# A change to a kernel

A Trainium2 kernel in raw Bass. Each change is traced through the code before it is run; then its result is given, and at the end why.

## The inputs

The reference program's inputs, by name, type and shape:

~~~text
x: float32 [4, 256, 256]
fside_BxSxS_0: float32 [4, 256, 256]
cond_512: float32 [4, 64]
L0_cond_w: float32 [256]
L0_cond_u: float32 [256]
L0_attn_W: float32 [256, 256]
L0_attn_g1: float32 [16]
L0_attn_g2: float32 [16]
L0_attn_g3: float32 [16]
L0_cond2_w: float32 [256]
L0_cond2_u: float32 [256]
L0_ffn_weight: bfloat16 [256, 256]
L0_ffn_bias: bfloat16 [256]
L1_cond_w: float32 [256]
L1_cond_u: float32 [256]
L1_attn_w_q: float32 [256, 256]
L1_attn_w_k: float32 [256, 256]
L1_attn_w_v: float32 [256, 256]
L1_attn_w_o: float32 [256, 256]
L1_cond2_w: float32 [256]
L1_cond2_u: float32 [256]
L1_ffn_w1: float32 [1024, 256]
L1_ffn_w2: float32 [256, 1024]
~~~

## The kernel

This version passes the check below. Parts that the changes do not touch are left out, as marked.

~~~python
from contextlib import ExitStack
import numpy as np
import concourse.bass as bass
from concourse import mybir
ALU = mybir.AluOpType
ACT = mybir.ActivationFunctionType
AX = mybir.AxisListType.X
F32 = mybir.dt.float32
BF16 = mybir.dt.bfloat16
F16 = mybir.dt.float16
UP = 1024.0
FP8 = mybir.dt.float8e4
P = 128
B, T, C = 4, 256, 256
HALF = C // P
TT = T // P
SEG = HALF * T
N = B * SEG
H, D = 16, 16
SLOT = 32
CH = 4
PAIRS = H // 2
LAYERS = 4
HID = 4 * C
EXP30 = float(np.exp(np.float32(30.0)))
ROUND = 12582912.0
EPS_RMS = float(np.finfo(np.float32).eps)
EPS_Q8 = 1e-6
EPS_BIT = 1e-5
BLOCKED = -1e30
QSCALE = float(D) ** -0.5
LOADS = ["ld_k0", "ld_k1", "ld_k2", "ld_k3", "ld_x0", "ld_x1", "ld_x2", "ld_x3", "ld_vec", "ld_cond",
         "ld_ident", "ld_gains", "ld_gcol", "ld_attn0", "ld_ffn0", "ld_attn1", "ld_rope", "ld_w1", "ld_w2"]
STEPS = [
    "cond_sum", "cond_tanh", "decay_exp", "ek_raw", "ekv_done", "decay_ready", "decay_edge", "prep_done",
    "pool_chain", "dve_chain", "act_chain", "pads_set",
    "m_done", "mv_done", "scan_done", "den_early", "num_early", "mid_added0", "mid_added1", "mid_added2", "back_added0", "back_added1",
    "back_added2", "ln_done", "rec_done", "gate_ready",
    "tanh_done", "a_done", "x_done",
    "proj0_done", "sq0_done", "ss0_done", "rs0_done", "k0_done", "v0_done", "ktr0_done", "kT0_done", "qT0_done",
    "gains_done", "ln_bias","qk0_done", "e0_done", "sums_done", "pv0_done", "y0_done", "ytr0_done", "yT0_done",
    "out0_done", "vcols_done", "rows0_done", "turned0_done",
    "amax_done", "w8max_done", "w8bc_done", "w8_done", "xmax_done", "xbc_done", "xq8_done", "ffn0_done", "y8_done",
# ... lines 44 to 50 stand in the diff
def build(nc, xT_d, kT_d, vec_d, cond_d, gains_d, gcol_d, attn0_d, ffn0_d, bias0_d, attn1_d, w1_d, w2_d,
          ident_d, rope_d, out_d):
    ctx = ExitStack()
    with ctx:
        def sb(name, shape, dt=F32):
            return ctx.enter_context(nc.sbuf_tensor(name, shape, dt))
        S = {n: ctx.enter_context(nc.semaphore(n)) for n in LOADS + STEPS}
        xT = sb("xT", [P, N])
        kT = sb("kT", [P, N])
        sg = sb("sg", [P, N])
        ek = sb("ek", [P, N])
        vf = sb("vf", [P, N])
        ekv = sb("ekv", [P, N])
        G = [sb(f"G{l}", [P, N]) for l in range(LAYERS)]
        RING = 3
        DT = [sb(f"DT{i}", [P, SEG + 8]) for i in range(2)]
        mid = sb("mid", [P, RING, 2, SEG])
        fwd = sb("fwd", [P, RING, 2, SEG])
        bwd = sb("bwd", [P, RING, 2, SEG])
        halfs = sb("halfs", [P, 2 * CH * T])
# ... lines 71 to 81 left out
        ones = sb("ones", [P, P])
# ... lines 83 to 111 left out
        wsc = cond[:, 2, 16:24]
# ... lines 113 to 120 left out
        bfv = halfs[:].bitcast(BF16).rearrange("p (n c t) -> p n c t", n=4, c=CH)
        qTb = [bfv[:, 0], bfv[:, 1]]
        kTb = [bfv[:, 2], bfv[:, 3]]
# ... lines 124 to 144 stand in the diff
        hqT = [kT[:, HID + i * HID // 2:HID + (i + 1) * HID // 2].bitcast(BF16) for i in range(2)]
        PS = ctx.enter_context(nc.psum_tensor("PS", [P, 4, 512], F32))
        PM = ctx.enter_context(nc.psum_tensor("PM", [P, 2, 512], F32))
        PO = ctx.enter_context(nc.psum_tensor("PO", [P, 2, 512], F32))
        def seg(b, lo=0, n=SEG):
            return slice(b * SEG + lo, b * SEG + lo + n)
        def wkv_at(n):
            return n // B, n % B, n % RING
        EARLY = 2
        WKV0 = {4 * i: EARLY + i for i in range(PAIRS)}
        WKV1 = {-18: 10, -12: 11, -6: 12, -2: 13, 2: 14, 5: 15}
        def steps0(p, lag):
            return [n for at, n in WKV0.items() if at + lag == p]
        def steps1(p, lag):
# ... lines 159 to 164 stand in the diff
            return vt[:, buf, row, :]
# ... lines 166 to 171 stand in the diff
        AT_K = (-13, -9, 3, 11)
        TILES = B * TT
# ... lines 174 to 192 left out
        def due(slots, p):
            return [i for i, at in enumerate(slots) if at == p]
# ... lines 195 to 198 left out
        def _(sp):
            for b in range(B):
                sp.dma_start(kT[:, seg(b)], kT_d[:, seg(b)]).then_inc(S[f"ld_k{b}"], 16)
                if b == 0:
                    sp.dma_start(cond[:], cond_d.partition_broadcast(P)).then_inc(S["ld_cond"], 16)
                    sp.dma_start(vec[:], vec_d).then_inc(S["ld_vec"], 16)
            for b in range(B):
                sp.dma_start(xT[:, seg(b)], xT_d[:, seg(b)]).then_inc(S[f"ld_x{b}"], 16)
            sp.dma_start(w0[:], attn0_d).then_inc(S["ld_attn0"], 16)
            sp.dma_start(ident[:], ident_d).then_inc(S["ld_ident"], 16)
            sp.dma_start(gains[:], gains_d.partition_broadcast(P)).then_inc(S["ld_gains"], 16)
            sp.dma_start(gcol[:], gcol_d).then_inc(S["ld_gcol"], 16)
# ... lines 211 to 222 stand in the diff
            for i in range(2):
                sp.wait_ge(S[f"stored{i}"], 16 * B * TT // 2)
        @block.gpsimd
        def _(pool):
            count = [0]
            def link(ins):
                count[0] += 1
                ins.then_inc(S["pool_chain"], 1)
                pool.wait_ge(S["pool_chain"], count[0])
            def wkv(n):
# ... lines 233 to 242 stand in the diff
                    pool.wait_ge(S["pv0_done"], CH * (b - 1))
                nc.gpsimd.tensor_tensor(vt[:, b % 2, :, 0:D], kp[:, b % 2, 0:TT * H, 0:D],
                                        gains[:, 2, None, :].broadcast_to([P, TT * H, D]),
                                        ALU.mult).then_inc(S["v0_done"], 1)
            nc.gpsimd.memset(lnmin[:], 2.0 ** -60).then_inc(S["ln_bias"], 1)
            nc.gpsimd.memset(epsc[:], EPS_RMS).then_inc(S["pads_set"], 1)
            for i in range(2):
                nc.gpsimd.memset(DT[i][:, 0:SEG + 1:T], 0.0).then_inc(S["decay_edge"], 1)
            pool.wait_ge(S["cond_tanh"], 1)
            nc.gpsimd.tensor_scalar(fb[:], cth[:], 0.05, 0.45, ALU.mult, ALU.add).then_inc(S["decay_ready"], 1)
            link(nc.gpsimd.tensor_scalar(dtf[:], cth[:], 0.25, 0.75, ALU.mult, ALU.add))
            pool.wait_ge(S["decay_exp"], 2)
            for l in range(LAYERS):
                nc.gpsimd.tensor_tensor(dec[:, l], dw[:, l, None, :].broadcast_to([P, B, HALF]),
                                        dtf[:, :, None].broadcast_to([P, B, HALF]),
                                        ALU.mult).then_inc(S["decay_ready"], 1)
            nc.gpsimd.memset(kp[:, 0], 0.0).then_inc(S["pads_set"], 1)
            nc.gpsimd.memset(kp[:, 1], 0.0).then_inc(S["pads_set"], 1)
            nc.gpsimd.memset(ones[:], 1.0).then_inc(S["pads_set"], 1)
# ... lines 262 to 292 left out
        def _(act):
            nc.scalar.preload_act_table_set("exp_and_others")
            def tanh(s, b):
                if s == 0:
                    act.wait_ge(S[f"ld_x{b}"], 16)
                else:
                    act.wait_ge(S["x_done"], B * (s - 1) + b + 1)
# ... lines 300 to 303 left out
                if s == 3:
                    act.wait_ge(S["vproj_done"], b + 1)
# ... lines 306 to 317 stand in the diff
                if n >= 2:
                    act.wait_ge(S["scan_done"], 4 * (n - 1))
                nc.scalar.activation(DT[n % 2][:, 0:SEG].rearrange("p (h t) -> p h t", t=T)[:, :, 1:T],
                                     dec[:, l, b, :, None].broadcast_to([P, HALF, T - 1]),
                                     ACT.Copy).then_inc(S["prep_done"], 1)
            def wkv(n):
                l, b, r = wkv_at(n)
                if n < EARLY:
                    act.wait_ge(S["den_early"], n + 1)
                else:
                    act.wait_ge(S[f"back_added{r}"], added(n))
                nc.scalar.activation(fwd[:, r, 0], fwd[:, r, 0], ACT.Ln, bias=lnmin[:]).then_inc(S["ln_done"], 1)
                act.wait_ge(S["ln_done"], n + 1)
                nc.scalar.activation(fwd[:, r, 0], fwd[:, r, 0], ACT.Exp, scale=-1.0).then_inc(S["rec_done"], 1)
            for b in range(B):
                act.wait_ge(S[f"ld_k{b}"], 16)
                nc.scalar.activation(ek[:, seg(b)], kT[:, seg(b)], ACT.Exp).then_inc(S["ek_raw"], 1)
                if b == 0:
                    act.wait_ge(S["ld_vec"], 16)
                    nc.scalar.activation(ew[:], vec[:, 0], ACT.Exp).then_inc(S["decay_exp"], 1)
                    act.wait_ge(S["decay_exp"], 1)
                    nc.scalar.activation(dw[:], ew[:], ACT.Exp, scale=-1.0).then_inc(S["decay_exp"], 1)
                    act.wait_ge(S["cond_sum"], 1)
                    nc.scalar.activation(cth[:], csum[:], ACT.Tanh, scale=0.5).then_inc(S["cond_tanh"], 1)
# ... lines 342 to 350 left out
            def rms(b):
# ... lines 352 to 354 left out
                act.wait_ge(S["pads_set"], 2)
                nc.scalar.activation(sq, PM[:, 0, :], ACT.Square).then_inc(S["sq0_done"], 1)
# ... lines 357 to 359 left out
                act.wait_ge(S["pads_set"], 3)
                nc.scalar.activation(rs[:], ss[:], ACT.Ln, scale=1.0 / D, bias=epsc[:]).then_inc(S["rs0_done"], 1)
                act.wait_ge(S["rs0_done"], 2 * b + 1)
                nc.scalar.activation(rs[:], rs[:], ACT.Exp, scale=-0.5).then_inc(S["rs0_done"], 1)
            def kT_copy(b):
# ... lines 365 to 368 left out
                nc.scalar.activation(khigh[b % 2], rows, ACT.Copy).then_inc(S["kT0_done"], 1)
                nc.scalar.activation(qhigh[b % 2], rows, ACT.Copy, scale=gq[:]).then_inc(S["kT0_done"], 1)
            def yT_copy(b, turned, used, done):
# ... lines 372 to 374 left out
                nc.scalar.activation(yT[:], PM[:, 1, :].rearrange("p (h t) -> p h t", h=HALF),
                                     ACT.Copy).then_inc(S[done], 1)
            def rows_copy(q, ready, used, done):
                act.wait_ge(S[ready], q + 1)
# ... lines 379 to 390 stand in the diff
                    prepare(n)
                if p < B * PAIRS:
# ... lines 393 to 395 left out
                    if p % 2 == 0:
                        nc.scalar.activation(E[:, p % 4], PS[:, 2 * (p % 2):2 * (p % 2) + 2, :], ACT.Exp,
                                             bias=negc[:], scale=escale[:]).then_inc(S["e0_done"], 1)
                    else:
# ... lines 400 to 402 left out
                        for i in range(2):
                            for v in range(TT):
                                nc.scalar.activation(E[:, p % 4, i, v * T:(v + 1) * T], PS[:, 2 + i, v * T:(v + 1) * T],
                                                     ACT.Exp, bias=negc[:], scale=escale[:],
                                                     accum_out=rsum[:, q % 2, 2 + i, v:v + 1]).then_inc(S["e0_done"], 1)
# ... lines 408 to 419 left out
            for b in range(B):
                act.wait_ge(S["ffn0_done"], b + 1)
                nc.scalar.activation(y8[:, b], PS[:, b, :], ACT.Copy, scale=sc8[:, 5:6]).then_inc(S["y8_done"], 1)
                if b >= 1:
                    tanh(2, b - 1)
# ... lines 425 to 435 stand in the diff
                    act.wait_ge(S["ffn1_done"], t - 1)
                nc.scalar.activation(hqT[t % 2], PO[:, 0, :].bitcast(BF16), ACT.Copy,
                                     bias=-128.0).then_inc(S["hqT_done"], 1)
            def square(t):
# ... lines 440 to 444 left out
                nc.scalar.activation(hsq[t], hrelu[t], ACT.Square).then_inc(S["sqr_done"], 1)
            def x3_copy(b):
                act.wait_ge(S["tok_done"], b + 1)
                nc.scalar.activation(x3tok[b], PM[:, 1, :].rearrange("p (u c) -> p u c", u=TT),
                                     ACT.Copy).then_inc(S["x3_done"], 1)
            for p in SLOTS1:
# ... lines 451 to 467 left out
                if 0 <= p < B * PAIRS:
                    if p >= 4:
                        act.wait_ge(S["pv1_done"], (p - 4) // 2 + 1)
                    for i in range(2):
                        act.wait_ge(S["s1_done"], 2 * p + i + 1)
                        nc.scalar.activation(E[:, p % 4, i, 0:384], PS[:, i, 0:384], ACT.Exp,
                                             scale=QSCALE).then_inc(S["e1_done"], 1)
                if p % 2 == 0 and 0 <= p // 2 - 2 < B * CH:
                    rows_copy(p // 2 - 2, "pv1_done", "turned1_done", "rows1_done")
                for bb in due(AT_V, p):
# ... lines 478 to 482 left out
                    nc.scalar.activation(vt[:, bb % 3, :, 0:D], PM[:, 0, :].rearrange("p (h d) -> p h d", d=D),
                                         ACT.Copy).then_inc(S["v1_done"], 1)
                for bb in due(AT_Q, p):
# ... lines 486 to 488 left out
                    nc.scalar.activation(qTb[bb % 2], PM[:].rearrange("p k (c t) -> p (k c) t", t=T),
                                         ACT.Copy).then_inc(S["qTb_done"], 1)
                for bb in due(AT_K, p):
# ... lines 492 to 496 left out
                    nc.scalar.activation(kTb[bb % 2], PM[:].rearrange("p k (c t) -> p (k c) t", t=T),
                                         ACT.Copy).then_inc(S["kTb_done"], 1)
                    nc.scalar.activation(kT1[bb % 3][:], PM[:].rearrange("p k (c t) -> p (k c) t", t=T),
                                         ACT.Copy).then_inc(S["kT1_done"], 1)
                if j == 5 and 0 <= b + 1 < B:
                    bb = b + 1
                    act.wait_ge(S["qre_done"], bb + 1)
                    if bb >= 2:
# ... lines 505 to 512 stand in the diff
            def link(ins):
                count[0] += 1
                ins.then_inc(S["dve_chain"], 1)
                dve.wait_ge(S["dve_chain"], count[0])
            def gate(n):
                l, b, r = wkv_at(n)
                dve.wait_ge(S["rec_done"], n + 1)
                if n < EARLY:
                    dve.wait_ge(S["num_early"], n + 1)
                nc.vector.scalar_tensor_tensor(G[l][:, seg(b)], fwd[:, r, 0], 1e8, fwd[:, r, 1], ALU.min,
                                               ALU.mult).then_inc(S["gate_ready"], 1)
            def inputs(n):
                l, b, r = wkv_at(n)
                if l == 0:
                    dve.wait_ge(S["ek_raw"], b + 1)
                    dve.wait_ge(S["decay_ready"], 1)
                    link(nc.vector.tensor_scalar(vf[:, seg(b)], kT[:, seg(b)], fb[:, b:b + 1], None, ALU.mult))
                    link(nc.vector.tensor_scalar(ek[:, seg(b)], ek[:, seg(b)], EXP30, None, ALU.min))
# ... lines 531 to 540 stand in the diff
            def ahead(n, i):
                l, b, r = wkv_at(n)
                src = (ek, ekv)[i]
                nc.vector.tensor_tensor_scan(fwd[:, r, i], DT[n % 2][:, 0:SEG], src[:, seg(b)], 0.0, ALU.mult,
                                             ALU.add).then_inc(S["scan_done"], 1)
# ... lines 546 to 560 stand in the diff
                for n in steps(p, 1):
                    for i in range(2):
                        ahead(n, i)
# ... lines 564 to 566 left out
            def gated(s, b):
                dve.wait_ge(S["tanh_done"], B * s + b + 1)
                dve.wait_ge(S["gate_ready"], B * s + b + 1)
                nc.vector.scalar_tensor_tensor(sg[:, seg(b)], sg[:, seg(b)], 1.0, G[s][:, seg(b)], ALU.add,
                                               ALU.mult).then_inc(S["a_done"], 1)
            def normed(b):
                dve.wait_ge(S["sq0_done"], b + 1)
                nc.vector.tensor_reduce(ss[:], sq.rearrange("p (h d) -> p h d", d=D), AX, ALU.add).then_inc(S["ss0_done"], 1)
                dve.wait_ge(S["rs0_done"], 2 * b + 2)
                dve.wait_ge(S["pads_set"], 3)
# ... lines 577 to 585 left out
            def low_parts(b):
                dve.wait_ge(S["kT0_done"], 2 * b + 2)
                rows = PM[:].rearrange("p k (c t) -> p (k c) t", t=T)
                nc.vector.scalar_tensor_tensor(khl[b % 2], khigh[b % 2], gcol[:, 2:3], rows, ALU.mult,
                                               ALU.add).then_inc(S["qT0_done"], 1)
                nc.vector.scalar_tensor_tensor(qlow[b % 2], rows, gq[:], qhigh[b % 2], ALU.mult,
                                               ALU.subtract).then_inc(S["qT0_done"], 1)
            def residual(done, n, s, b):
                dve.wait_ge(S[done], n)
                nc.vector.tensor_tensor(xT[:, seg(b)], PM[:, 1, :], xT[:, seg(b)], ALU.add).then_inc(S["x_done"], 1)
            dve.wait_ge(S["ld_cond"], 16)
            nc.vector.tensor_reduce(csum[:], cond[:], AX, ALU.add).then_inc(S["cond_sum"], 1)
# ... lines 598 to 614 left out
            link(nc.vector.reciprocal(gq[:], gmax[:]))
            link(nc.vector.tensor_scalar(gq[:], gq[:], gcol[:, 0:1], gcol[:, 1:2], ALU.mult, ALU.mult))
            nc.vector.tensor_scalar(gains[:, 2], gains[:, 2], 1 / UP, None, ALU.mult).then_inc(S["gains_done"], 1)
# ... lines 618 to 621 left out
            summed(1, 0, "den_early")
            ahead(1, 1)
            behind(1, 1)
# ... lines 625 to 630 stand in the diff
                ins = nc.vector.tensor_reduce(rsum[:, q % 2, 0:2, :],
                                              E[:, p % 4].rearrange("p i (v t) -> p i v t", v=TT), AX, ALU.add)
                ins.then_inc(S["sums_done"], 1)
            def v_over_sums(q):
# ... lines 635 to 637 left out
                link(nc.vector.reciprocal(rrec[:, q % 4], rsum[:, q % 2]))
# ... lines 639 to 641 left out
                nc.vector.tensor_tensor(rows[:, :, :, D:2 * D], rows[:, :, :, 0:D],
                                        rrec[:, q % 4].rearrange("p g v -> p v g")[:, :, :, None]
                                        .broadcast_to([P, TT, 4, D]), ALU.mult).then_inc(S["vcols_done"], 1)
            def group_out(q):
# ... lines 646 to 655 left out
                nc.vector.tensor_tensor(ytok[:, :, c * 64:(c + 1) * 64].rearrange("p u (g d) -> p u g d", g=4),
                                        rows[:, :, :, D:2 * D], ytmp[:], ALU.add).then_inc(S["y0_done"], 1)
            def gated_max(b):
                gated(1, b)
                dve.wait_ge(S["a_done"], B + b + 1)
                link(nc.vector.tensor_reduce(pm[:, b:b + 1], sg[:, seg(b)], AX, ALU.max, apply_absolute_value=True))
            def weight8():
                dve.wait_ge(S["w8bc_done"], 1)
                link(nc.vector.tensor_reduce(sc8[:, 2:3], PM[:, 0, 0:P], AX, ALU.max))
                link(nc.vector.tensor_scalar(sc8[:, 2:3], sc8[:, 2:3], EPS_Q8, None, ALU.max))
                link(nc.vector.reciprocal(sc8[:, 6:7], sc8[:, 2:3]))
                nc.vector.tensor_scalar(w8q[:], w8[:], sc8[:, 6:7], None, ALU.mult,
# ... lines 668 to 673 stand in the diff
                    weight8()
                if B * PAIRS + 5 <= p < 2 * B + B * PAIRS:
# ... lines 676 to 691 left out
                if p == 2:
# ... lines 693 to 695 left out
                    nc.vector.tensor_reduce(sc8[:, 0:1], w8[:].rearrange("p h c -> p (h c)"), AX, ALU.max,
                                            apply_absolute_value=True).then_inc(S["w8max_done"], 1)
            gated_max(B - 1)
            nc.vector.tensor_reduce(sc8[:, 1:2], pm[:], AX, ALU.max).then_inc(S["xmax_done"], 1)
# ... lines 700 to 704 left out
            for b in range(B):
                nc.vector.tensor_scalar(xq8[:, seg(b)], sg[:, seg(b)], sc8[:, 7:8], None,
                                        ALU.mult, saturate=False).then_inc(S["xq8_done"], 1)
            for b in range(B):
# ... lines 709 to 712 left out
                nc.vector.tensor_tensor(xT[:, seg(b)], xT[:, seg(b)], y8[:, b], ALU.add).then_inc(S["x_done"], 1)
                if 1 <= b <= 2:
                    gated(2, b - 1)
            def rotary(b, u):
# ... lines 717 to 726 left out
                nc.vector.tensor_tensor(rot2[u][:, :, hd:D], ps[:, :, 0:hd],
                                        rope[:, u, 1, None, hd:D].broadcast_to([P, rows, hd]),
                                        ALU.mult).then_inc(S["rope_done"], 1)
                dve.wait_ge(S["rope_done"], TT * b + u + 1)
                dve.wait_ge(S["padq_done"], b + 1)
                for n in range(2):
                    nc.vector.tensor_tensor(kp[:, b % 2, (n * TT + u) * H:(n * TT + u + 1) * H, 0:D],
                                            rot1[u][:, n * H:(n + 1) * H, :], rot2[u][:, n * H:(n + 1) * H, :],
                                            ALU.add).then_inc(S["qkp_done"], 1)
            def negmax(n):
# ... lines 737 to 740 left out
                for u, (lo, hi) in enumerate(((0, P), (P, 3 * P))):
                    at0 = max_bank(n)
                    nc.vector.tensor_reduce(kp[:, b % 2, u * H + 2 * j:u * H + 2 * j + 2, D], PS[:, at0:at0 + 2, lo:hi], AX,
                                            ALU.max, negate=True).then_inc(S["negmax_done"], 1)
            def heads_out(q):
# ... lines 746 to 748 left out
                link(nc.vector.reciprocal(rrec[:, q % 4].rearrange("p g u -> p u g"), rows[:, :, :, D]))
                if b >= 1 and c == 0:
                    dve.wait_ge(S["ytr1_done"], b)
                nc.vector.tensor_tensor(ytok[:, :, c * 64:(c + 1) * 64].rearrange("p u (g d) -> p u g d", g=4),
# ... lines 753 to 774 stand in the diff
                    dve.wait_ge(S["xqtr_done"], b - 1)
                dve.wait_ge(S["tok_done"], b + 1)
                a = PM[:, 0, :].rearrange("p (u c) -> p u c", u=TT)
                link(nc.vector.tensor_reduce(f[:, 0], a, AX, ALU.max, apply_absolute_value=True))
                link(nc.vector.tensor_scalar(f[:, 1], f[:, 0], EPS_BIT, None, ALU.max))
# ... lines 780 to 788 stand in the diff
            def xqT_copy(b):
                dve.wait_ge(S["xqtr_done"], b + 1)
                nc.vector.tensor_copy(xqT[b].rearrange("p u k t -> p (u k t)"),
                                      PM[:, 0, 0:SEG // 2].bitcast(BF16)).then_inc(S["xqT_done"], 1)
            def relu(t):
# ... lines 794 to 801 left out
                nc.vector.tensor_scalar(hrelu[t], PS[:, at0:at0 + 2, :], 0.0, None, ALU.max,
                                        ALU.max, accum_out=f[:, 6, u:u + 1]).then_inc(S["relu_done"], 1)
# ... lines 804 to 812 left out
            def hidden_q(t):
# ... lines 814 to 817 left out
                nc.vector.tensor_scalar(hqb[t % 4], hsq[t], fs[:, b, 10, u:u + 1], 128.0, ALU.mult,
                                        ALU.add).then_inc(S["hq_done"], 1)
            def final(t):
                b, u = divmod(t, TT)
                dve.wait_ge(S["ffn1_done"], t + 1)
                dve.wait_ge(S["x3_done"], b + 1)
                if t >= 2:
                    dve.wait_ge(S[f"stored{t % 2}"], 16 * (t // 2))
                nc.vector.scalar_tensor_tensor(otile[:, t % 2], PO[:, 1, u * C:(u + 1) * C], fs[:, b, 11, u:u + 1], x3tok[b][:, u],
                                               ALU.mult, ALU.add).then_inc(S["res_done"], 1)
# ... lines 828 to 830 left out
            for p in SLOTS1:
# ... lines 832 to 846 left out
                for t in due(HIDDEN_Q, p):
                    hidden_q(t)
                for t in due(FINAL, p):
# ... lines 850 to 852 left out
                for bb in due(AT_QK, p):
                    if bb == 0:
# ... lines 855 to 870 stand in the diff
        @block.tensor
        def _(pe):
            def project0(b):
# ... lines 874 to 876 left out
                else:
                    pe.wait_ge(S["qT0_done"], 2 * b)
# ... lines 879 to 883 left out
            def turn(b, first, done, wait):
# ... lines 885 to 891 left out
                ins.then_inc(S[done], 1)
            def scores0(p):
                b, j = divmod(p, PAIRS)
                c = j // 2
                if j == 0:
                    pe.wait_ge(S["qT0_done"], 2 * b + 2)
# ... lines 898 to 918 left out
            def turn_rows(q, ready, done):
# ... lines 920 to 923 left out
                ins.then_inc(S[done], 1)
            def turn_y(b, done, wait):
# ... lines 926 to 931 left out
                ins.then_inc(S[done], 1)
            def project_out(w, ready, n, done):
                pe.wait_ge(S[ready], n)
                for o in range(HALF):
                    for k in range(HALF):
                        ins = nc.tensor.matmul(PM[:, 1, o * T:(o + 1) * T], w[:, k, o * P:(o + 1) * P], yT[:, k, :],
                                               start=(k == 0), stop=(k == HALF - 1))
                ins.then_inc(S[done], 1)
# ... lines 940 to 944 left out
            turn(0, 0, "ktr0_done", [("k0_done", 1)])
            for p in range(SLOTS0):
# ... lines 947 to 952 stand in the diff
                    values0((p - 3) // 2)
                if j == 1 and b + 1 < B:
                    project0(b + 1)
                if j == 4 and b + 1 < B:
                    turn(b + 1, 0, "ktr0_done", [("k0_done", b + 2)] + ([("x_done", b - 1)] if b >= 2 else []))
                if j == 6 and 1 <= b <= B:
                    turn_y(b - 1, "ytr0_done", [("y0_done", CH * b), ("qT0_done", 2 * min(b + 2, B))])
                if j == 7 and 1 <= b <= B:
                    project_out(w0[:, 1], "yT0_done", b, "out0_done")
                if p == (B - 1) * PAIRS:
                    pe.wait_ge(S["qT0_done"], 2 * B)
# ... lines 964 to 980 left out
            def project_qk(b):
# ... lines 982 to 986 left out
                if b >= 2:
                    pe.wait_ge(S["qT1_done"], b - 1)
# ... lines 989 to 1058 left out
            def token_rows(b):
                pe.wait_ge(S["a_done"], 3 * B + b + 1)
                pe.wait_ge(S["x_done"], 2 * B + b + 1)
                pe.wait_ge(S["qT1_done"], min(b + 3, B))
                pe.wait_ge(S["wscale_done"], 1)
                if b >= 1:
                    pe.wait_ge(S["xqT_done"], b)
                    pe.wait_ge(S["x3_done"], b)
# ... lines 1067 to 1071 left out
                ins.then_inc(S["tok_done"], 1)
            def turn_x(b):
                pe.wait_ge(S["xqb_done"], b + 1)
# ... lines 1075 to 1080 left out
            def hidden(t):
                b, u = divmod(t, TT)
                pe.wait_ge(S["xqT_done"], b + 1)
                pe.wait_ge(S["wq_done"], 2)
# ... lines 1085 to 1109 left out
            def down(t):
# ... lines 1111 to 1116 left out
                for k in range(HID // P):
                    ins = nc.tensor.matmul(PO[:, 1, u * C:(u + 1) * C], hqT[t % 2][:, k * P:(k + 1) * P], w2q[:, k * C:(k + 1) * C],
                                           start=(k == 0), stop=(k == HID // P - 1))
                ins.then_inc(S["ffn1_done"], 1)
            for p in SLOTS1:
                b, j = p // PAIRS, p % PAIRS
                if 0 <= p < B * PAIRS:
# ... lines 1124 to 1135 stand in the diff
                    values1((p - 3) // 2)
                for bb in due(AT_QK, p):
                    project_qk(bb)
                for bb in due(AT_V, p):
                    project_v(bb)
                for bb in due(AT_Q, p):
                    turn(bb, 0, "qtr_done", [("qkp_done", 2 * TT * (bb + 1)), ("padq_done", bb + 1), ("v1_done", bb + 1)])
                for bb in due(AT_K, p):
# ... lines 1144 to 1150 stand in the diff
                                             ("qT1_done", min(bb + 3, B))] + ([("x3_done", bb)] if bb >= 1 else []))
                for bb in due(PROJ_OUT1, p):
                    project_out(w1a[:, :, 3, :], "yT1_done", bb + 1, "out1_done")
                for bb in due(TOKENS, p):
                    token_rows(bb)
                for bb in due(TURN_X, p):
                    turn_x(bb)
                for t in due(HIDDEN, p):
# ... lines 1159 to 1172 left out
    both = np.stack([np.concatenate([cos, cos], 1), np.concatenate([-sin, sin], 1)], 1)
# ... lines 1174 to 1209 left out
~~~

## The check

Each version is built for the chip and then run in the instruction-level simulator with its race detector on. The run must end, and the outputs must be finite and agree with the reference within bounds. A version can fail by a data race, a semaphore race, a deadlock, NaN or inf, wrong values, a read of memory that it has not written, or a refusal by the build. The simulator fills memory that was never written with NaN and refuses most reads of bytes that still belong to an earlier tile. The race detector takes semaphore waits and drains, with what follows from them, as order. Queue order serves between TensorE's matmuls and transposes, except in the row-tile case below; on another engine it does not order a compute instruction's write after an earlier compute instruction's read, whatever the distance. It also counts as data races, when nothing orders them, two engines on one PSUM bank and 32-partition quadrant, reads included; two matmuls from different row tiles of one tiling mode into one bank and quadrant; and two Pool instructions in which different Q7 cores both read or both write the same 16 partitions, the cores being counted from each operand's start partition. A wait on an engine's compute instruction covers its earlier compute instructions. Most reads of SBUF or PSUM bytes last written under another tensor's name are refused, padding included.

## Change 1, to the kernel above

~~~diff
--- before.py
+++ after.py
@@ -44,7 +44,7 @@
     "qkproj_done", "vproj_done", "v_ones", "rope_done", "qkp_done", "padq_done", "v1_done", "qtr_done", "qTb_done", "ktr_done",
     "kT1_done", "kTb_done", "mx_mm_done", "negmax_done", "qre_done", "qT1_done", "s1_done", "e1_done",
     "pv1_done", "rows1_done", "turned1_done", "y1_done", "ytr1_done", "yT1_done", "out1_done",
-    "wabs_done", "wsum_done", "wscale_done", "wround_done", "wq_done", "tok_done", "x3_done", "xqb_done",
+    "wabs_done", "wsum_done", "wscale_done", "wround_done", "wint_done", "wq_done", "tok_done", "x3_done", "xqb_done",
     "xqtr_done", "xqT_done", "hid_done", "relu_done", "rowscale_done", "sqr_done", "hq_done", "hqtr_done",
     "hqT_done", "ffn1_done", "res_done", "stored0", "stored1",
 ]
@@ -124,21 +124,21 @@
         rot1 = [G[1][:, i * SEG:(i + 1) * SEG].rearrange("p (h d) -> p h d", d=D) for i in range(2)]
         rot2 = [G[1][:, (2 + i) * SEG:(3 + i) * SEG].rearrange("p (h d) -> p h d", d=D) for i in range(2)]
         w1a = G[0][:, :].rearrange("p (h n c) -> p h n c", h=HALF, n=4)
-        otile = mid[:, 2, 0, :].rearrange("p (i c) -> p i c", i=2)
+        otile = ek[:, 0:SEG].rearrange("p (i c) -> p i c", i=2)
         xq8 = E[:, 0, 0, :].bitcast(FP8)
         y8 = E[:, 1, :, :].rearrange("p r c -> p (r c)").bitcast(BF16).rearrange("p (b c) -> p b c", b=B)
-        w1f = ek[:, :]
-        w2f = ekv[:, :]
-        w1q = vf[:, 0:N // 2].bitcast(BF16)
-        w2q = vf[:, N // 2:N].bitcast(BF16)
+        w1f = G[3][:, :]
+        w2f = halfs[:, :]
+        w1q = mid[:, 2].rearrange("p n c -> p (n c)").bitcast(BF16)
+        w2q = bwd[:, 2].rearrange("p n c -> p (n c)").bitcast(BF16)
         x3tok = [G[2][:, i * SEG:(i + 1) * SEG].rearrange("p (u c) -> p u c", u=TT) for i in range(B)]
-        xrnd = [fwd[:, 0, i, :].rearrange("p (u c) -> p u c", u=TT) for i in range(2)]
-        xqb = [mid[:, 0, i, 0:SEG // 2].bitcast(BF16).rearrange("p (u c) -> p u c", u=TT) for i in range(2)]
-        xqT = [bwd[:, 0, i // 2, (i % 2) * SEG // 2:(i % 2 + 1) * SEG // 2].bitcast(BF16)
+        xrnd = G[1][:, 0:SEG].rearrange("p (u c) -> p u c", u=TT)
+        xqb = [G[1][:, (2 + i) * SEG // 2:(3 + i) * SEG // 2].bitcast(BF16).rearrange("p (u c) -> p u c", u=TT) for i in range(2)]
+        xqT = [G[1][:, (4 + i) * SEG // 2:(5 + i) * SEG // 2].bitcast(BF16)
                .rearrange("p (u k t) -> p u k t", u=TT, k=HALF) for i in range(B)]
         hrelu = [fwd[:, 1 + i % 2].rearrange("p n c -> p (n c)") for i in range(6)] \
-            + [bwd[:, 1 + i].rearrange("p n c -> p (n c)") for i in range(2)]
-        hsq = [bwd[:, 1 + i % 2].rearrange("p n c -> p (n c)") for i in range(4)] \
+            + [bwd[:, 1].rearrange("p n c -> p (n c)"), ekv[:, 0:HID]]
+        hsq = [vf[:, i % 2 * HID:(i % 2 + 1) * HID] for i in range(4)] \
             + [E[:, i].rearrange("p n c -> p (n c)") for i in range(4)]
         hqb = [kT[:, i * HID // 2:(i + 1) * HID // 2].bitcast(BF16) for i in range(2)] \
             + [TP[1][:, 2 * i:2 * i + 2, :].rearrange("p c t -> p (c t)").bitcast(BF16) for i in range(2)]
@@ -159,6 +159,8 @@
             return [n for at, n in WKV1.items() if at + lag == p]
         def exps(slots):
             return (slots + 1) // 2 + slots // 2 * 2 * TT
+        def pair_at(n):
+            return n % 2
         def added(n):
             return 16 * len([m for m in range(EARLY, n + 1) if m % RING == n % RING])
         def vt_col(buf, row):
@@ -166,6 +168,11 @@
         def head_rows(c, g):
             return 4 * c + g
         SLOTS0 = B * PAIRS + 9
+        WEIGHT_ABS = (0, 4)
+        WEIGHT_SUM = 9
+        WEIGHT_ROUND = (12, 20)
+        WEIGHT_INT = (16, 24)
+        CLAMP = (6, 8)
         AT_QK = (-16, -12, 0, 8)
         AT_V = (-15, -11, 1, 9)
         AT_Q = (-14, -10, 2, 10)
@@ -211,12 +218,10 @@
             sp.dma_start(w8[:], ffn0_d).then_inc(S["ld_ffn0"], 16)
             sp.dma_start(bias8[:], bias0_d).then_inc(S["ld_ffn0"], 16)
             sp.dma_start(rope[:], rope_d).then_inc(S["ld_rope"], 16)
+            sp.dma_start(w1f, w1_d).then_inc(S["ld_w1"], 16)
+            sp.dma_start(w2f, w2_d).then_inc(S["ld_w2"], 16)
             sp.wait_ge(S["a_done"], B)
             sp.dma_start(w1a, attn1_d).then_inc(S["ld_attn1"], 16)
-            sp.wait_ge(S["scan_done"], 4 * LAYERS * B)
-            sp.wait_ge(S["m_done"], LAYERS * B)
-            sp.dma_start(w1f, w1_d).then_inc(S["ld_w1"], 16)
-            sp.dma_start(w2f, w2_d).then_inc(S["ld_w2"], 16)
             for t in range(B * TT):
                 sp.wait_ge(S["res_done"], t + 1)
                 sp.dma_start(out_d[t * P:(t + 1) * P, :], otile[:, t % 2, :]).then_inc(S[f"stored{t % 2}"], 16)
@@ -233,10 +238,10 @@
                 l, b, r = wkv_at(n)
                 pool.wait_ge(S["mv_done"], n + 1)
                 pool.wait_ge(S["scan_done"], 4 * n + 2)
-                nc.gpsimd.dma_start(fwd[:, r], mid[:, r], accum_op=ALU.add).then_inc(S[f"mid_added{r}"], 16)
+                nc.gpsimd.dma_start(fwd[:, r], mid[:, pair_at(n)], accum_op=ALU.add).then_inc(S[f"mid_added{r}"], 16)
                 pool.wait_ge(S[f"mid_added{r}"], added(n))
                 pool.wait_ge(S["scan_done"], 4 * n + 4)
-                nc.gpsimd.dma_start(fwd[:, r], bwd[:, r], accum_op=ALU.add).then_inc(S[f"back_added{r}"], 16)
+                nc.gpsimd.dma_start(fwd[:, r], bwd[:, pair_at(n)], accum_op=ALU.add).then_inc(S[f"back_added{r}"], 16)
             def v_rows(b):
                 pool.wait_ge(S["k0_done"], b + 1)
                 if b >= 2:
@@ -306,12 +311,12 @@
                 nc.scalar.activation(sg[:, seg(b)], xT[:, seg(b)], ACT.Tanh, scale=0.5).then_inc(S["tanh_done"], 1)
             def prepare(n):
                 l, b, r = wkv_at(n)
-                if RING <= n < RING + EARLY:
-                    act.wait_ge(S["den_early"], n - RING + 1)
-                elif n >= RING + EARLY:
-                    act.wait_ge(S[f"mid_added{r}"], added(n - RING))
+                if 2 <= n < 2 + EARLY:
+                    act.wait_ge(S["den_early"], n - 1)
+                elif n >= 2 + EARLY:
+                    act.wait_ge(S[f"mid_added{(n - 2) % RING}"], added(n - 2))
                 for h in range(HALF):
-                    nc.scalar.activation(mid[:, r, 0, h * T:(h + 1) * T], kT[:, seg(b, h * T, T)], ACT.Exp,
+                    nc.scalar.activation(mid[:, pair_at(n), 0, h * T:(h + 1) * T], kT[:, seg(b, h * T, T)], ACT.Exp,
                                          bias=vec[:, 1, l, h:h + 1]).then_inc(S["prep_done"], 1)
                 if n == 0:
                     act.wait_ge(S["decay_ready"], 1 + LAYERS)
@@ -379,12 +384,30 @@
                 if q >= 2:
                     act.wait_ge(S[used], q - 1)
                 nc.scalar.activation(yc[:, q % 2], PO[:, q % 2, 0:T], ACT.Copy).then_inc(S[done], 1)
+            def weight_abs(n):
+                act.wait_ge(S[f"ld_w{n + 1}"], 16)
+                nc.scalar.activation(G[2][:, :], (w1f, w2f)[n], ACT.Abs,
+                                     accum_out=wsc[:, n:n + 1]).then_inc(S["wabs_done"], 1)
+            def weight_round(n):
+                act.wait_ge(S["wscale_done"], 1)
+                w = (w1f, w2f)[n]
+                nc.scalar.activation(w, w, ACT.Copy, scale=wsc[:, 4 + n:5 + n],
+                                     bias=ROUND).then_inc(S["wround_done"], 1)
+            def weight_int(n):
+                act.wait_ge(S["wround_done"], n + 1)
+                nc.scalar.activation((w1q, w2q)[n], (w1f, w2f)[n], ACT.Copy, bias=-ROUND).then_inc(S["wint_done"], 1)
             rms(0)
             wkv(1)
             act.wait_ge(S["gains_done"], 1)
             kT_copy(0)
             for p in range(SLOTS0):
                 b, j = divmod(p, PAIRS)
+                for n in due(WEIGHT_ABS, p):
+                    weight_abs(n)
+                for n in due(WEIGHT_ROUND, p):
+                    weight_round(n)
+                for n in due(WEIGHT_INT, p):
+                    weight_int(n)
                 for n in steps0(p, 6):
                     wkv(n)
                 for n in steps0(p, -1):
@@ -425,11 +448,6 @@
             tanh(2, B - 1)
             prepare(min(WKV1.values()))
             nc.scalar.preload_act_table_set("natural_log_exp_and_others")
-            def weight_round(n):
-                act.wait_ge(S["wscale_done"], 1)
-                w = (w1f, w2f)[n]
-                nc.scalar.activation(w, w, ACT.Copy, scale=wsc[:, 4 + n:5 + n],
-                                     bias=ROUND).then_inc(S["wround_done"], 1)
             def hqT_copy(t):
                 act.wait_ge(S["hqtr_done"], t + 1)
                 if t >= 2:
@@ -505,8 +523,6 @@
                         act.wait_ge(S["s1_done"], 2 * PAIRS * (bb - 1))
                     nc.scalar.activation(qT1[bb % 2][:, :, :], PM[:].rearrange("p k (c t) -> p (k c) t", t=T),
                                          ACT.Copy).then_inc(S["qT1_done"], 1)
-                if p in (16, 18):
-                    weight_round((p - 16) // 2)
         @block.vector
         def _(dve):
             count = [0]
@@ -531,10 +547,11 @@
                     nc.vector.tensor_tensor(ekv[:, seg(b)], ek[:, seg(b)], vf[:, seg(b)],
                                             ALU.mult).then_inc(S["ekv_done"], 1)
                 dve.wait_ge(S["prep_done"], 3 * (n + 1))
-                nc.vector.scalar_tensor_tensor(mid[:, r, 0], mid[:, r, 0], EXP30, ek[:, seg(b)], ALU.min,
+                m = mid[:, pair_at(n)]
+                nc.vector.scalar_tensor_tensor(m[:, 0], m[:, 0], EXP30, ek[:, seg(b)], ALU.min,
                                                ALU.subtract).then_inc(S["m_done"], 1)
                 dve.wait_ge(S["m_done"], n + 1)
-                nc.vector.tensor_tensor(mid[:, r, 1], mid[:, r, 0], vf[:, seg(b)], ALU.mult).then_inc(S["mv_done"], 1)
+                nc.vector.tensor_tensor(m[:, 1], m[:, 0], vf[:, seg(b)], ALU.mult).then_inc(S["mv_done"], 1)
                 if n >= RING:
                     dve.wait_ge(S["gate_ready"], n + 1 - RING)
                 dve.wait_ge(S["ekv_done"], b + 1)
@@ -546,15 +563,17 @@
             def behind(n, i):
                 l, b, r = wkv_at(n)
                 src = (ek, ekv)[i]
-                nc.vector.tensor_tensor_scan(bwd[:, r, i][:, ::-1], DT[n % 2][:, 1:SEG + 1][:, ::-1],
+                if n >= 2 + EARLY:
+                    dve.wait_ge(S[f"back_added{(n - 2) % RING}"], added(n - 2))
+                nc.vector.tensor_tensor_scan(bwd[:, pair_at(n), i][:, ::-1], DT[n % 2][:, 1:SEG + 1][:, ::-1],
                                              src[:, seg(b)][:, ::-1], 0.0, ALU.mult,
                                              ALU.add).then_inc(S["scan_done"], 1)
             def summed(n, i, done):
                 r = n % RING
                 dve.wait_ge(S["scan_done"], 4 * n + 2 + 2 * i)
-                link(nc.vector.tensor_tensor(fwd[:, r, i], fwd[:, r, i], bwd[:, r, i], ALU.add))
+                link(nc.vector.tensor_tensor(fwd[:, r, i], fwd[:, r, i], bwd[:, pair_at(n), i], ALU.add))
                 dve.wait_ge(S["mv_done"], n + 1)
-                nc.vector.tensor_tensor(fwd[:, r, i], fwd[:, r, i], mid[:, r, i], ALU.add).then_inc(S[done], 1)
+                nc.vector.tensor_tensor(fwd[:, r, i], fwd[:, r, i], mid[:, pair_at(n), i], ALU.add).then_inc(S[done], 1)
             def wkv(steps, p):
                 for n in steps(p, 0):
                     inputs(n)
@@ -625,6 +644,11 @@
             low_parts(0)
             summed(1, 1, "num_early")
             gate(1)
+            def weight_scale():
+                dve.wait_ge(S["wsum_done"], 1)
+                link(nc.vector.tensor_scalar(wsc[:, 2:4], PM[:, 1, 0:2], 1.0 / (HID * C), EPS_BIT, ALU.mult,
+                                             ALU.max))
+                nc.vector.reciprocal(wsc[:, 4:6], wsc[:, 2:4]).then_inc(S["wscale_done"], 1)
             def sums(p):
                 q = p // 2
                 dve.wait_ge(S["e0_done"], exps(p + 1))
@@ -668,6 +692,8 @@
                                         saturate=False).then_inc(S["w8_done"], 1)
             for p in range(SLOTS0):
                 b, j = divmod(p, PAIRS)
+                if p == WEIGHT_SUM + 1:
+                    weight_scale()
                 if j == 6 and b + 1 < B:
                     low_parts(b + 1)
                 if p == (B - 1) * PAIRS + 1:
@@ -753,22 +779,10 @@
                                         rows[:, :, :, 0:D],
                                         rrec[:, q % 4].rearrange("p g u -> p u g")[:, :, :, None]
                                         .broadcast_to([P, TT, 4, D]), ALU.mult).then_inc(S["y1_done"], 1)
-            def weight_abs():
-                dve.wait_ge(S["ld_w1"], 16)
-                link(nc.vector.tensor_reduce(wsc[:, 0:1], w1f, AX, ALU.add, apply_absolute_value=True))
-                dve.wait_ge(S["ld_w2"], 16)
-                nc.vector.tensor_reduce(wsc[:, 1:2], w2f, AX, ALU.add,
-                                        apply_absolute_value=True).then_inc(S["wabs_done"], 1)
-            def weight_scale():
-                dve.wait_ge(S["wsum_done"], 1)
-                link(nc.vector.tensor_scalar(wsc[:, 2:4], PM[:, 0, 0:2], 1.0 / (HID * C), EPS_BIT, ALU.mult,
-                                             ALU.max))
-                nc.vector.reciprocal(wsc[:, 4:6], wsc[:, 2:4]).then_inc(S["wscale_done"], 1)
             def weight_ternary(n):
-                w, q = ((w1f, w1q), (w2f, w2q))[n]
-                dve.wait_ge(S["wround_done"], n + 1)
-                link(nc.vector.tensor_scalar(q, w, -ROUND, 1.0, ALU.add, ALU.min))
-                nc.vector.tensor_scalar(q, q, -1.0, None, ALU.max).then_inc(S["wq_done"], 1)
+                q = (w1q, w2q)[n]
+                dve.wait_ge(S["wint_done"], n + 1)
+                nc.vector.tensor_scalar(q, q, 1.0, -1.0, ALU.min, ALU.max).then_inc(S["wq_done"], 1)
             def quantise(b):
                 f = fs[:, b]
                 if b >= 2:
@@ -780,9 +794,9 @@
                 link(nc.vector.reciprocal(f[:, 2], f[:, 1]))
                 link(nc.vector.tensor_scalar(f[:, 3], f[:, 2], 127.0, None, ALU.mult))
                 for u in range(TT):
-                    link(nc.vector.tensor_scalar(xrnd[b % 2][:, u], a[:, u], f[:, 3, u:u + 1], ROUND, ALU.mult,
+                    link(nc.vector.tensor_scalar(xrnd[:, u], a[:, u], f[:, 3, u:u + 1], ROUND, ALU.mult,
                                                  ALU.add))
-                nc.vector.tensor_scalar(xqb[b % 2], xrnd[b % 2], -ROUND, 127.0, ALU.add,
+                nc.vector.tensor_scalar(xqb[b % 2], xrnd, -ROUND, 127.0, ALU.add,
                                         ALU.min).then_inc(S["xqb_done"], 1)
                 link(nc.vector.tensor_scalar(f[:, 4], f[:, 1], wsc[:, 2:3], 1.0 / 127.0, ALU.mult, ALU.mult))
                 link(nc.vector.tensor_tensor(f[:, 5], f[:, 4], f[:, 4], ALU.mult))
@@ -855,16 +869,12 @@
                         dve.wait_ge(S["ld_rope"], 16)
                     for u in range(TT):
                         rotary(bb, u)
-                if p == 12:
-                    weight_abs()
-                if p == 15:
-                    weight_scale()
                 if 0 <= p + LEAD < B * PAIRS:
                     negmax(p + LEAD)
                 if p <= B * PAIRS and p % 2 == 0 and p >= 6:
                     heads_out(p // 2 - 3)
-                if p in (18, 20):
-                    weight_ternary((p - 18) // 2)
+                for n in due(CLAMP, p):
+                    weight_ternary(n)
                 for n in steps1(p, 7):
                     gate(n)
                 wkv(steps1, p)
@@ -947,6 +957,14 @@
                 b, j = divmod(p, PAIRS)
                 if p < B * PAIRS:
                     scores0(p)
+                if p == WEIGHT_SUM:
+                    pe.wait_ge(S["wabs_done"], 2)
+                    pe.wait_ge(S["pads_set"], 4)
+                    pe.wait_ge(S["qT0_done"], 2 * (b + 1))
+                    if b >= 2:
+                        pe.wait_ge(S["x_done"], b - 1)
+                    nc.tensor.matmul(PM[:, 1, 0:2], ones[:], wsc[:, 0:2], start=True, stop=True)\
+                        .then_inc(S["wsum_done"], 1)
                 if p % 2 == 1 and 0 <= (p - 5) // 2 < B * CH:
                     turn_rows((p - 5) // 2, "rows0_done", "turned0_done")
                 if p % 2 == 1 and 0 <= (p - 3) // 2 < B * CH:
@@ -1124,12 +1142,6 @@
                     scores1(p)
                 if 0 <= p + LEAD < B * PAIRS:
                     maxima(p + LEAD)
-                if p == 15:
-                    pe.wait_ge(S["wabs_done"], 1)
-                    pe.wait_ge(S["pads_set"], 4)
-                    pe.wait_ge(S["qT1_done"], B - 1)
-                    nc.tensor.matmul(PM[:, 0, 0:2], ones[:], wsc[:, 0:2], start=True, stop=True)\
-                        .then_inc(S["wsum_done"], 1)
                 if p % 2 == 1 and 0 <= (p - 5) // 2 < B * CH:
                     turn_rows((p - 5) // 2, "rows1_done", "turned1_done")
                 if p % 2 == 1 and 0 <= (p - 3) // 2 < B * CH:
@@ -1144,7 +1156,6 @@
                     turn(bb, TT * H, "ktr_done", [("qTb_done", bb + 1)])
                 if j == 5 and 0 <= b + 1 < B:
                     turn(b + 1, 0, "qre_done", [("negmax_done", 2 * PAIRS * (b + 2)), ("kT1_done", min(b + 3, B))]
-                         + ([("wscale_done", 1)] if b >= 2 else [])
                          + ([("x_done", 2 * B + b - 1), ("xqT_done", b - 1), ("x3_done", b - 1)] if b >= 2 else []))
                 for bb in due(TURN_Y1, p):
                     turn_y(bb, "ytr1_done", [("y1_done", CH * (bb + 1)), ("kT1_done", min(bb + 4, B)),
~~~

### Trace

1. Hunks in order.
 - STEPS gains `wint_done`.
 - Views: `otile` to `ek[:,0:512]`, `w1f` to `G[3]`, `w2f` to `halfs`, `w1q`/`w2q` to `mid[:,2]`/`bwd[:,2]`, one `xrnd` plus `xqb`, `xqT` in `G[1]`, `hrelu[7]` in `ekv`, `hsq[0..3]` in `vf`.
 - `pair_at(n) = n % 2` and slot constants are added.
 - SP: w1/w2 loads lose the `a_done`, `scan_done` and `m_done` waits.
 - Pool: both accumulating DMAs read pair slots.
 - ACT `prepare`: the waits look back two steps. ACT also gains weight_abs, weight_round and weight_int in phase 0, and loses the late rounds.
 - DVE: inputs, behind and summed use pair slots; weight_scale moves to p=10, the clamps to 6 and 8; xrnd is single.
 - PE: the sum matmul moves from `PM[:,0]` at phase-1 p=15 to `PM[:,1]` at phase-0 p=9, and one `wscale_done` wait goes.

2. Sizes. N = 2048 floats. `halfs` is 2*4*256 = 2048, so it holds w2. `mid[:,2]` is 2*512 floats, or 2048 bf16 values, and `bwd[:,2]` the same. In `G[1]`, xrnd takes 0–511, the xqb pair 512–1023, and the four xqT 1024–2047, without overlap. `vf` holds two hsq of 1024. SBUF does not grow, and one more semaphore leaves the listed names below the 256 on the core, of which some are reserved.

3. Is mid safe on two slots? `prepare(2)` and `prepare(3)` wait `den_early` 1 and 2, which `summed(0,0)` and `summed(1,0)` raise after their last read of `mid[...,0]`. Half 1 is written by DVE in `inputs(2)`; the earlier reader `summed(0,1)` raises `num_early`, and `gate(0)` and `gate(1)` wait for it before the loop. For n=4 the wait is `mid_added2 >= added(2)` = 16. For n=15 it is `mid_added1 >= added(13)`, with m = 4,7,10,13, so 64, exactly the fourth increment. DVE's write to half 1 follows through `prep_done >= 3*(n+1)`. The slots are ordered.

4. Could the new prepare wait deadlock? `prepare(2)` lies before the loop, since `steps0(p,-1)` gives p=-1; the call itself is left out. den_early 1 needs scan_done 2 and mv_done 1, hence only prepare(0) and the exp of k. `prepare(2)` already had to wait for scan_done 4. In the loop, prepare(4) stands at p=7, while ACT `wkv(2)` at p=6 already waited for the later back addition. Near the end, prepare(15) at p=5 needs the mid addition of n=13, whose inputs run at p=-2 and scans at -1. No cycle appears.

5. bwd. `behind(n)` for n≥4 waits `back_added` of n-2, the DMA reader. For n=2,3 the readers are linked first instructions of `summed`. For n=15 the DVE waits at p=7 on n=13, scanned at p=-1 and 0. Pool needs mv_done 14 and scan_done 54 and 56 for that, all already issued. Slot 2 of mid and bwd is no longer written by WKV.

6. The early weight loads. `G[3]` is first written by `gate(12)` in phase 1, p=-6+7=1; the last read of w1f is weight_int(0) at phase-0 p=16. `halfs` becomes qTb/kTb from p=-14 in phase 1, on ACT, long after weight_int(1) at p=24, with many cross-engine waits between. Whether the left-out view lines place a phase-0 tensor in `halfs` is not visible; the printed lines show none.

7. `weight_abs` writes `G[2]` twice, at p=0 and p=4. Is the second write ordered? Between them ACT takes scores from PS banks which alternate by p%2, and reusing those requires earlier exps; the exact waits are left out. Gate(8), the first real write of G[2], comes at p=24+7 on DVE after `rec_done` from ACT, which covers both. Abs is in every table set by the Trainium skill's ScalarE page, as cheap filler. `accum_out` goes to wsc inside `cond`, whose reader `cond_sum` ACT has already awaited.

8. The sum matmul at p=9. b=1, so `qT0_done >= 4`: low_parts(0) and low_parts(1) each add 2, the second at DVE p=6, and each awaited kT0_done, so both DVE and ACT have left PM. turn_y(0) uses `PM[:,1]` only at p=14. wabs_done 2 comes from ACT p=4; pads_set 4 counts epsc, kp twice and ones. DVE weight_scale at p=10 waits wsum_done, and nothing upstream depends on DVE p=10. Neither clashes nor stalls.

9. Who next writes `PM[:,1]`? project0(2) follows at once in slot 9; its lines are left out, but rms reads only `PM[:,0,:]`, 512 columns of one bank. turn(2) at p=12 waits `k0_done` 3. That increment follows project0(2) and sq0_done 3; if DVE issues normed(2) after the top of slot 10, the wait covers weight_scale. The call is left out; low_parts stands two slots behind its turn and weight8 one slot behind its matmul, so a slot of 10 or later is consistent. The PSUM page of the Trainium skill makes a write against a read of one bank an error, so this is the riskiest place.

10. Rounding. weight_round(0) at p=12 waits wscale_done, which follows the wabs read, so the in-place write is ordered. weight_int waits wround_done n+1. Subtracting ROUND gives small integers, exact in bf16; the clamp `min 1, max -1` equals the former pair. Hidden waits wq_done 2, raised at p=6 and 8.

11. Late aliases. Is hsq in `vf` written before `inputs(15)` reads vf? hidden waits wq_done 2, set by DVE at p=8, after inputs(15) at p=5; relu and square follow. `ekv` as hrelu[7] and `ek` as otile come later on DVE still, past the scan at p=7. `bwd[:,1]` as hrelu[6] was read by n=15's DMA, and gate(15) has followed back_added through ACT by then.

12. `G[1]` against rotary. The last rotary is at p=8. quantise(0) needs y1 of b=0, whose heads_out(3) is at p=12, so it follows on the same engine behind links. With one xrnd, quantise(1) rewrites it after `xqb_done`; the two links after that instruction cover the read.

13. The removed `wscale_done` wait in the turn guarded `PM[:,0,0:2]`, no longer used by the sum; token_rows keeps its own. Forecast: the version likely passes. The riskiest access is the DVE read of `PM[:,1,0:2]`, closed by turn's `("k0_done", b + 2)` if normed(2) stands after it; the other doubt is unseen use of `halfs`.

Verdict before the run: it passes the check (chance of passing: 73 in 100).

### Result

The version passed the check. It also gave the right result on a Trainium2 chip.

## Why change 1 passed

A near version failed with a data race:

~~~text
PsumBankConflict: PSUM bank conflict (core 0): Activation READ(PM) and the earlier PE WRITE(PM) both use PSUM bank 5, partitions 0-31, and nothing orders them: the earlier instruction is PE instruction #81 and engine Activation is only synchronized with PE instructions through #80.
Prior Instruction I-2226 :  PE Matmult wait:S[qT0_done]>=2 out=[dt.float32@PM_set+512:[[1024, 128], [1, 2]]] in=[dt.float32@cond_set+144:[[256, 128], [1, 2]], dt.float32@ones_set:[[128, 128], [1, 128]]] start_tensor_calc=True stop_tensor_calc=True tile_size=(128, 128) tile_position=(0, 0)  update:S[wsum_done]++1
[cut]
~~~

From that version to this one (the hunks that bear on the fault; 4 others are left out):

~~~diff
--- before.py
+++ after.py
@@ -169,7 +169,8 @@
             return 4 * c + g
         SLOTS0 = B * PAIRS + 9
-        WEIGHT_ABS = (1, 3)
-        WEIGHT_SUM = 5
-        WEIGHT_ROUND = (9, 17)
+        WEIGHT_ABS = (0, 4)
+        WEIGHT_SUM = 9
+        WEIGHT_ROUND = (12, 20)
+        WEIGHT_INT = (16, 24)
         CLAMP = (6, 8)
         AT_QK = (-16, -12, 0, 8)
~~~

The place most easily broken is the sum matmul into `PM[:, 1, 0:2]`, now among the phase-0 turns. `turn(b + 1, ...)` at `j == 4` fills PM; ACT `kT_copy` and DVE `low_parts` then read it, the latter at `j == 6`. The matmul must fall outside that window.

Here `WEIGHT_SUM = 9` gives b = 1, so `pe.wait_ge(S["qT0_done"], 2 * (b + 1))` asks for 4. The fourth increment ends `low_parts(1)`, which itself waited `kT0_done` 4, so both engines' reads of turn(1) are over. The next turn comes at p = 12.

In the near version `WEIGHT_SUM = 5` gives b = 0. The message shows the resulting `wait:S[qT0_done]>=2`, met by `low_parts(0)`. The matmul, PE #81, therefore follows turn(1) of p = 4 with nothing holding it until PM is read. ACT had synchronised only through #80, likely the last matmul of `scores0(5)`, which the printed slot issues just before the sum matmul, and reads bank 5, which is `PM[:, 1]`. The ACT instruction is not named; likely it is `kT_copy(1)`.

The rule is the check's: two engines on one PSUM bank and quadrant need an order, reads included. The PSUM page calls it a hardware error too. The near version on a chip: not run.

The trace in hindsight. The forecast was right. Step 8 decided it: at p=9 the wait is 4, and `low_parts(1)` at p=6 supplies it after `kT0_done`. Steps 3 and 5 recount: `added(2)` is 16, `added(13)` is 64, and 54 and 56 for n=13.

Step 13 ranked the later DVE read as riskiest, while the near version broke on the earlier ACT read that step 8 closes. Steps 6, 7 and 9 rested on left-out lines: phase-0 use of `halfs`, the ACT score waits, and the place of `normed(2)`. The pass settles for the checker that none of these makes a fault.

To carry over. When a small matmul is slipped into a PSUM bank that a software pipeline already uses, evaluate its wait at the chosen slot and check that it covers every reader of the last fill issued before that slot, not of the fill before it.
